# A change to a kernel

A Trainium2 kernel in raw Bass. Each change is traced through the code before it is run; then its result is given, and at the end why.

## The inputs

From the reference program:

~~~python
kernel_name = 'mk_sandwich_d2_jaxref_r8_29ce76'
~~~

The reference program's inputs, by name, type and shape:

~~~text
L0_attn_x: float32 [2, 2048, 128]
L0_attn_Wxproj: float32 [96, 128]
L0_attn_Wdt: float32 [1, 64]
L0_attn_bdt: float32 [1]
L0_attn_Wxs: float32 [16, 128]
L0_attn_A_log: float32 [1, 16]
L0_attn_Wout: float32 [128, 16]
L0_attn_Dp: float32 [128]
L0_ffn_Wg: float32 [8, 128]
L0_ffn_W1: float32 [8, 256, 128]
L0_ffn_W2: float32 [8, 128, 256]
L0_ffn_W3: float32 [8, 256, 128]
L1_attn_gamma: float32 [128]
L1_attn_w_q: float32 [128, 128]
L1_attn_w_kv: float32 [128, 256]
L1_attn_w_out: float32 [128, 128]
L1_ffn_Wg: float32 [8, 128, 512]
L1_ffn_Wu: float32 [8, 128, 512]
L1_ffn_Wd: float32 [8, 512, 128]
L1_ffn_Wr: float32 [128, 8]
~~~

## The kernel

This version passes the check below. Parts that the changes do not touch are left out, as marked.

~~~python
from contextlib import ExitStack
import numpy as np
import concourse.bass as bass
from concourse import mybir
from concourse.bass import ds
F32 = mybir.dt.float32
U32 = mybir.dt.uint32
I32 = mybir.dt.int32
BF16 = mybir.dt.bfloat16
ALU = mybir.AluOpType
ACT = mybir.ActivationFunctionType
AX = mybir.AxisListType
P = 128
NB, L, D = 2, 2048, 128
T = NB * L // P
TB = T // NB
CH = 4
J = TB // CH
W = J * P
NS = 16
E0, CAP, H0 = 8, NB * L // 8, 256
EPS = 1e-5
# ... lines 23 to 38 left out
LEAD = 1
ROWS = D + E0
XG = 12
class Tally:
    def __init__(self, eng, sem):
        self.eng, self.sem, self.base, self.i, self.per, self.k = eng, sem, 0, 0, 0, 0
# ... lines 45 to 50 left out
    def mark(self, ins):
        ins.then_inc(self.sem, 1)
        self.k += 1
        return self.k
    def wait(self, k=None):
        self.eng.wait_ge(self.sem, LEAD + self.i * self.per + (self.base + (self.k if k is None else k)))
def program(nc, inp, outs):
    with ExitStack() as ctx:
        def sb(name, shape, dt=F32):
            return ctx.enter_context(nc.sbuf_tensor(name, shape, dt))
        leading = []
        def sem(name):
            leading.append(ctx.enter_context(nc.semaphore(name)))
            return leading[-1]
        def sw_sem(name):
            return ctx.enter_context(nc.semaphore(name))
        bank = [ctx.enter_context(nc.psum_tensor(f"bank{i}", [P, 512], F32)) for i in range(8)]
# ... lines 68 to 70 left out
        y_dram = nc.dram_tensor("y_dram", [2 * T * P + NT * P + W, D], F32, kind="Internal").ap()
        CON = ("wa", "wxp", "wdt", "bdt", "alog", "wout", "dp", "ident", "wg0")
        LATER = ("blk", "tri", "bits", "low_bit", "quad", "spread", "pcol", "tile128", "emask", "wqkv", "gamma", "wo", "wr", "wo_t",
                 "sums_of", "pairs_of", "one_row", "form_main", "form_rest", "form_pair", "form_one", "mask_head", "tri128", "iota_t", "slot_pad", "choice128", "rev8")
        X = sb("X", [P, NB, CH, W])
        ident = sb("ident", [P, P])
        mhalf = sb("mhalf", [P, 16])
        ones = sb("ones", [P, P])
        arena = sb("arena", [P, 14336])
        def part(at, n, dt=F32):
            v = arena[:, at:at + n]
            return v if dt == F32 else v.bitcast(dt)
# ... lines 83 to 95 stand in the diff
        mv = sb("mv", [P, NB, J, 2])
# ... lines 97 to 111 stand in the diff
        x1T = sb("x1T", [P, NB, W])
        sT = sb("sT", [E0, NB, W])
        wg0 = sb("wg0", [P, E0])
        zero = sb("zero", [P, 4, D])
        blk = sb("blk", [P, P])
        tri = sb("tri", [P, P])
        bits = sb("bits", [P, ROUNDS + 1, 4], U32)
# ... lines 119 to 124 stand in the diff
        onesW = sb("onesW", [P, SEG])
        tile128_b = sb("tile128_b", [P, T], BF16)
        blk_b = sb("blk_b", [P, P], BF16)
        tri_b = sb("tri_b", [P, P], BF16)
# ... lines 129 to 132 left out
        step = sb("step", [P, 1], U32)
# ... lines 134 to 199 left out
        both = part(12032, 128, BF16).rearrange("p (e t) -> p e t", e=E1)
# ... lines 201 to 344 left out
        c_acc = [sw_sem(f"c_added_{k}") for k in range(4)]
        s_pch = sem("pool_chain")
        s_w1 = sem("ffn1_weights")
# ... lines 348 to 354 stand in the diff
        s_dvech = sem("dve_chain")
        s_actch = sem("act_chain")
        s_wdt = sem("wdt_product")
        s_wa = sem("wa_ready")
        s_ea = sem("exp_alog")
        a_var = sem("a_var")
        a_rstd = sem("a_rstd")
        a_xnmr = sem("a_shift")
        a_xn = sem("a_xn")
# ... lines 364 to 369 stand in the diff
        a_hc = sem("a_hc")
        a_y = sem("a_y")
        a_yvar = sem("a_y_var")
        a_yrstd = sem("a_y_rstd")
        a_ynmr = sem("a_y_shift")
        a_yn = sem("a_yn")
        a_x1var = sem("a_x1_var")
        a_x1rstd = sem("a_x1_rstd")
        a_x1n = sem("a_x1n")
        a_x1t_ps = sem("a_x1t_in_psum")
        a_x1t = sem("a_x1t")
        a_st_ps = sem("a_score_rows_in_psum")
        a_st = sem("a_score_rows")
# ... lines 383 to 391 stand in the diff
        def early(g, n):
            return isinstance(g.n, int) and g.n < n
        class Tile:
            def __init__(self, i, k):
                self.n, self.lap, self.ring, self.pair = 4 * i + k, i + k // 4, k % 4, k % 2
        def straight(count, step, lead, lag):
            for s in range(-lead, count + lag):
                step(lambda d: Tile(0, s + d) if 0 <= s + d < count else None)
        def pipeline(eng, count, step, lead, lag, chain=None, per=0):
            def alone(s):
                if chain:
                    chain.begin(0, 0)
                step(lambda d: Tile(0, s + d) if 0 <= s + d < count else None)
# ... lines 405 to 425 left out
        def groups(eng, step, lead, lag, first, chain=None, per=0):
# ... lines 427 to 447 left out
        SCORES = 16 * 2 * NB
# ... lines 449 to 454 left out
        Xv = X[:, :, :, :].rearrange("p b c (j d) -> p c b j d", j=J)
        @block.sync
        def _(sp):
# ... lines 458 to 462 left out
            for c in range(CH):
                for b in range(NB):
                    sp.dma_start(Xv[:, c, b], x_d[c, :, b]).then_inc(s_x[c], 16)
            for name in LATER:
                sp.dma_start(tiles[name][:], inp[name]).then_inc(s_later, 16)
            for c in range(CH):
                for b in range(NB):
                    sp.wait_ge(a_x1n, LEAD + c * 2 + b + 1)
                    sp.dma_start(row_d[c, b, :, :, 0:D], row[:, b]).then_inc(a_rowst, 16)
                for b in range(NB):
                    sp.wait_ge(a_st, LEAD + c * 2 + b + 1)
                    for h in range(2):
                        q = 2 * (CH * b + c) + h
                        sp.dma_start(srch[q:P:16, :], sT[:, b, h * SEG:(h + 1) * SEG]).then_inc(a_scst, 16)
            sp.wait_ge(a_rowst, LEAD + 32 * CH)
            sp.wait_ge(a_scst, LEAD + SCORES * CH)
# ... lines 479 to 483 left out
            for k in range(4):
                sp.wait_ge(c_acc[k], 16 * E0)
# ... lines 486 to 496 left out
            def store_rows(at):
                g = at(0)
                if g:
                    sp.wait_ge(q_row, LEAD + g.n + 1)
                    sp.dma_start(row3_d[ds(g.place, 1)].rearrange("o p j d -> (o p) j d"),
                                 row[:, g.b]).then_inc(q_rowst[g.b], 16)
            groups(sp, store_rows, 0, 0, 0)
            sp.wait_ge(f_weights, LEAD + 2)
            for u in range(2):
                sp.wait_ge(q_rowst[u], LEAD + 16 * CH)
# ... lines 507 to 521 left out
            sp.wait_ge(s_out, LEAD + 16 * NB * CH)
        @block.gpsimd
        def _(pool):
            nc.gpsimd.memset(mhalf[:], -0.5)
            nc.gpsimd.memset(ones[:], 1.0)
            nc.gpsimd.memset(carry[:], 0.0).then_inc(s_fill, 1)
            pool.wait_ge(s_fill, LEAD + 1)
            nc.gpsimd.memset(onesW[:], 1.0)
            nc.gpsimd.memset(zero[:], 0.0).then_inc(s_fill, 1)
# ... lines 531 to 547 stand in the diff
            pc = Tally(pool, s_pch)
            def pool_gate(n):
                pc.wait()
                pc.mark(nc.gpsimd.tensor_tensor(pgate[:, n:n + 1], ones[:, 0:1], ones[:, 0:1], ALU.add))
# ... lines 552 to 555 left out
            def gather0(e):
                pool.wait_ge(c_lst, LEAD + e + 1)
                for k in range(4):
# ... lines 559 to 561 left out
                    nc.gpsimd.indirect_dma_start(xg[:, n % XG], None, x1row_dram,
                                                 bass.IndirectOffsetOnAxis(ap=idx[:, e, k:k + 1].bitcast(U32), axis=0)
                                                 ).then_inc(c_xg[n % 8], 16)
            def add0(e):
# ... lines 566 to 568 left out
                for k in range(4):
                    n = 4 * e + k
                    pool.wait_ge(c_yw, LEAD + n + 1)
                    nc.gpsimd.indirect_dma_start(sum_dram, bass.IndirectOffsetOnAxis(ap=idx[:, e, k:k + 1].bitcast(U32),
                                                                                     axis=0),
# ... lines 574 to 580 left out
            def power(out, u, wait, n, done):
                pool.wait_ge(wait, LEAD + n)
                nc.gpsimd.tensor_tensor(out, ve[:, u], mhalf[:, 0:J], ALU.pow).then_inc(done, 1)
# ... lines 584 to 590 left out
            def key_pass(at):
# ... lines 592 to 598 left out
                if g:
                    power(rstd[:, g.b], g.b, d_xvar, g.n + 1, d_xrstd)
                    pool.wait_ge(d_xrstd, LEAD + g.n + 1)
                    nc.gpsimd.tensor_tensor(std_x2[:, g.b], ve[:, g.b], rstd[:, g.b], ALU.mult).then_inc(d_std, 1)
# ... lines 603 to 614 left out
            for u in range(2):
                pool.wait_ge(q_rowst[u], LEAD + 16 * CH)
            pool.wait_ge(f_wst, LEAD + 16)
            def route(at):
# ... lines 619 to 627 left out
                if o:
# ... lines 629 to 631 left out
                    nc.gpsimd.indirect_dma_start(y_dram, bass.IndirectOffsetOnAxis(ap=sidx1[:, o.n:o.n + 1].bitcast(U32),
                                                                                   axis=0),
                                                 yr[:, o.ring], None).then_inc(f_st[o.ring], 16)
            straight(NT, route, 3, 3)
            def last_factor(at):
# ... lines 637 to 640 left out
                at_least(pool, g_out, g.n - 1)
                pc.mark(nc.gpsimd.tensor_tensor(nmr[:, g.b], mv[:, g.b, :, 0], rstd[:, g.b], ALU.mult))
                pc.wait()
                nc.gpsimd.tensor_tensor(nmr[:, g.b], shift2[:, g.place], nmr[:, g.b], ALU.subtract).then_inc(g_nmr, 1)
            each_group(last_factor, 0)
        @block.scalar
        def _(act):
            ch = Tally(act, s_actch)
            tiles = dict(wa=wa, wxp=wxp, wdt=wdt, bdt=bdt, alog=negA, wout=wout, dp=dp, ident=ident, wg0=wg0)
            for name in CON:
                act.dma_start(tiles[name][:], inp[name]).then_inc(s_const, 16)
            for each in leading[2 * opening // 3:opening]:
                act.sem_inc(each, LEAD)
            act.wait_ge(s_alog, LEAD + 1)
# ... lines 655 to 706 stand in the diff
            act.wait_ge(c_mxps, LEAD + 2)
            nc.scalar.activation(base[:, 2:3], bank[4][:, 0:1], ACT.Copy, scale=-1.0).then_inc(c_ex, 1)
            act.wait_ge(c_ex, LEAD + 1)
            nc.scalar.activation(ex[:], srch[:], ACT.Exp, bias=base[:, 2:3]).then_inc(c_ex, 1)
            def places(e):
                act.wait_ge(c_hotb, LEAD + e + 1)
                at_least(act, c_lps, e - 1)
                nc.scalar.activation(oneB[:, e % 2, :, 0:16], hotB[:, e % 2], ACT.Copy, scale=pcol[:, 0:1]).then_inc(c_valp, 1)
# ... lines 715 to 717 left out
            nc.scalar.activation(wo_wr[:], bank[0][:, E1:2 * E1], ACT.Copy).then_inc(r_wr, 1)
            def move0(at):
                n, m, o = at(1), at(0), at(-1)
                if n:
# ... lines 722 to 724 left out
                    nc.scalar.activation(xgT[:, n.pair], bank[0][:, 0:P], ACT.Copy).then_inc(c_xt, 1)
# ... lines 726 to 728 left out
                if o:
# ... lines 730 to 732 left out
                    nc.scalar.activation(gT[:, o.pair], bank[4 + o.pair][:, 0:H0], ACT.Copy).then_inc(c_gt, 1)
# ... lines 734 to 743 left out
            def key_pass(at):
                g, m = at(1), at(0)
                def evict(j):
                    if m:
# ... lines 748 to 752 left out
                        nc.scalar.activation(kx[:, j, :, P + 1 + HALF:], qkv[:, NV:NKV].rearrange("p (h n) -> p h n", h=HD),
                                             ACT.Copy).then_inc(d_kv, 1)
                        nc.scalar.activation(vx[:, j, :, 1:], qkv[:, 0:NV].rearrange("p (h e) -> p h e", h=HD),
                                             ACT.Copy).then_inc(d_kv, 1)
# ... lines 757 to 759 left out
                if m:
                    act.wait_ge(d_qt, LEAD + m.n + 1)
                    nc.scalar.activation(qT[:, ds(m.place, 1)].rearrange("p o w -> p (o w)"), bank[7][:],
                                         ACT.Copy).then_inc(q_t, 1)
                evict(3)
                if g:
# ... lines 766 to 768 left out
                    normalise(lambda j: xn[:, g.b, j], tokens(g), g.b).then_inc(d_xn, 1)
# ... lines 770 to 772 left out
                    nc.scalar.activation(xnT[:, g.b], bank[0][:], ACT.Copy).then_inc(d_xt, 1)
            groups(act, key_pass, 1, 0, 2)
            def query_pass(at):
# ... lines 776 to 779 left out
                if m:
                    act.wait_ge(q_otps, LEAD + m.n + 1)
                    nc.scalar.activation(oT[:], bank[6][:], ACT.Copy).then_inc(q_ot, 1)
# ... lines 783 to 785 left out
                if l:
                    act.wait_ge(q_out, LEAD + 2 * l.n + 1)
                    nc.scalar.activation(outT[:, 0], bank[3][:], ACT.Copy).then_inc(q_num, 1)
                if n:
# ... lines 790 to 792 left out
                    nc.scalar.activation(pairs[:], bank[RISE[0]][:], ACT.Square, bias=one_row[:, 0:1]).then_inc(q_sq, 1)
            each_group(query_pass, 2)
            for q in range(len(QUARTERS)):
                act.wait_ge(r_one_hots, LEAD + 2 * q + 1)
                nc.scalar.activation(one_hi[:, q, 1].rearrange("p n t -> p (n t)"), one_hi[:, q, 0].rearrange("p n t -> p (n t)"),
                                     ACT.Copy, scale=pcol1[:, 0:1]).then_inc(r_places, 1)
                if q == 0:
                    act.wait_ge(r_choices, LEAD + 2)
                    nc.scalar.activation(top[:, 1], top[:, 1], ACT.Exp).then_inc(f_weights, 1)
            act.wait_ge(s_w1, LEAD + 32)
            act.wait_ge(r_lists, LEAD + 1)
            def move(at):
                k, m = at(2), at(0)
                if k:
# ... lines 807 to 809 left out
                    nc.scalar.activation(xrT[:, k.ring], bank[(0, 7)[k.pair]][:, 0:D], ACT.Copy).then_inc(f_xt, 1)
# ... lines 811 to 813 left out
                if k:
# ... lines 815 to 817 left out
                    nc.scalar.activation(wnow[:, k.pair], wgu[:, ds(e, 1)].rearrange("p o n -> p (o n)"),
                                         ACT.Copy).then_inc(f_w, 1)
            pipeline(act, NT, move, 2, 0)
            x_l = X[:].rearrange("p b c (j d) -> p (b c) j d", j=J)
            def finish(at):
# ... lines 823 to 825 left out
                for j in range(J):
                    last = nc.scalar.activation(x_l[:, g.place, j], x_l[:, g.place, j], ACT.Identity,
                                                bias=nmr[:, g.b, j:j + 1])
# ... lines 829 to 831 left out
        def _(dve):
            ch = Tally(dve, s_dvech)
            def stats(src, b, mean_var, out, ready):
                nc.vector.memset(gate[:], 0.0)
                for j in range(J):
                    last = nc.vector.bn_stats(st[:, b, j], src(j))
                ch.mark(last)
# ... lines 839 to 854 stand in the diff
            nc.vector.tensor_scalar(negA[:], negA[:], 85.0, None, ALU.min).then_inc(s_alog, 1)
            nc.vector.tensor_scalar(diagD[:], ident[:], dp[:, 0:1], None, ALU.mult)
            dve.wait_ge(s_ea, LEAD + 1)
            nc.vector.tensor_scalar(negA[:], negA[:], -1.0, None, ALU.mult)
# ... lines 859 to 919 stand in the diff
            def count(thr, out, junk):
                return nc.vector.tensor_scalar(junk[:], srch[:], thr.bitcast(F32), None, ALU.is_ge, ALU.add, accum_out=out)
            ch.begin(0, 0)
# ... lines 923 to 925 left out
            ch.mark(nc.vector.memset(step[:], 0))
            ch.wait()
            dve.wait_ge(a_scst, LEAD + SCORES * CH)
            count(step[:], cntb[:, 0:1], hit).then_inc(c_cnt, 1)
            nc.vector.tensor_reduce(cg[:, 3:4], srch[:], AX.X, ALU.max).then_inc(c_mx, 1)
            dve.wait_ge(c_tot, LEAD + 1)
            ch.mark(nc.vector.tensor_scalar(step[:].bitcast(I32), total[:, 0:1], float(CAP), -1.0, ALU.is_lt, ALU.mult))
            ch.wait()
            ch.mark(nc.vector.tensor_tensor(cand[:, 0], bits[:, 0], step[:].to_broadcast([P, 4]), ALU.bitwise_xor))
            ch.wait()
            def spread_max():
# ... lines 937 to 940 left out
                nc.vector.tensor_copy(mrow[:, 1].rearrange("p (e s) -> p e s", e=E0),
                                      mrow[:, 0, 0:E0].unsqueeze(2).to_broadcast([1, E0, 16])).then_inc(c_mx, 1)
# ... lines 943 to 959 left out
            count(cand[:, 1, 1:2], cntb[:, 0:1], hit).then_inc(c_cnt, 1)
# ... lines 961 to 1059 left out
            def stats1(src, u, ready):
# ... lines 1061 to 1071 left out
                if ready is not None:
                    last.then_inc(ready, 1)
# ... lines 1074 to 1076 left out
            def shift(u, wait, n, done):
                dve.wait_ge(wait, LEAD + n)
                nc.vector.scalar_tensor_tensor(nmr[:, u], mv[:, u, :, 0], -1.0, rstd[:, u], ALU.mult,
                                               ALU.mult).then_inc(done, 1)
# ... lines 1081 to 1093 left out
            def key_pass(at):
# ... lines 1095 to 1114 left out
                if g:
# ... lines 1116 to 1118 left out
                    for j in range(J):
                        xc = xl[:, ds(g.place, 1), j].rearrange("p o d -> p (o d)")
# ... lines 1121 to 1147 left out
            def do(ins):
                ch.mark(ins)
                ch.wait()
            def add_logits(m):
                ts = slice(J * m.place, J * m.place + J)
                nc.vector.tensor_tensor(tmp[:, 0:J], bank[6][:, 0:J * E1].rearrange("p (j e) -> p j e", j=J),
                                        rstd[:, m.b].unsqueeze(2).to_broadcast([P, J, E1]), ALU.mult).then_inc(q_lgc, 1)
# ... lines 1155 to 1169 left out
            def mix(m):
                for j in range(J):
                    xc = xl[:, m.place, j]
# ... lines 1173 to 1313 left out
            def finish(at):
                m, l = at(0), at(-1)
                if m:
                    dve.wait_ge(g_sum, LEAD + m.n + 1)
                    at_least(dve, g_nmr, m.n - 1)
# ... lines 1319 to 1321 left out
                if l:
                    dve.wait_ge(g_rstd, LEAD + l.n + 1)
                    for j in range(J):
                        last = nc.vector.scalar_tensor_tensor(xl[:, l.place, j], bank[l.n][:, j * P:(j + 1) * P],
                                                              rstd[:, l.b, j:j + 1], xl[:, l.place, j], ALU.mult, ALU.add)
                    last.then_inc(g_x, 1)
            each_group(finish, 1)
        @block.tensor
        def _(pe):
            for each in leading[opening:] + leading[0:opening // 3]:
                pe.sem_inc(each, LEAD)
# ... lines 1333 to 1379 stand in the diff
                nc.tensor.matmul(bank[7][:, 0:columns], blk_b[:], cntb[:, 0:columns], start=True, stop=True).then_inc(c_tot, 1)
            total(0, 1)
            nc.tensor.matmul(bank[0][:, 0:E1], ones[:], wr[:], start=True, stop=True).then_inc(r_wr, 1)
            pe.wait_ge(c_mx, LEAD + 1)
            nc.tensor.transpose(bank[3][0:1, 0:P], cg[:, 3:4], ident[:]).then_inc(c_mxps, 1)
            for r in range(ROUNDS):
                total(r + 1, 3)
                if r == 2:
                    pe.wait_ge(c_mx, LEAD + 2)
                    nc.tensor.matmul(bank[4][:, 0:1], mrow[:, 1], ones[0:1, 0:1], start=True, stop=True).then_inc(c_mxps, 1)
# ... lines 1390 to 1402 left out
            nc.tensor.matmul(bank[6][:, 8:16], ones[:], wst[:, 1], start=True, stop=True).then_inc(c_mxps, 1)
# ... lines 1404 to 1425 left out
            def experts0(at):
# ... lines 1427 to 1429 left out
                if n:
# ... lines 1431 to 1433 left out
                    nc.tensor.transpose(bank[0][:, 0:P], xg[:, n.n % XG, 0:D], ident[:]).then_inc(c_xtps, 1)
# ... lines 1435 to 1463 left out
            def key_pass(at):
# ... lines 1465 to 1471 left out
                def accumulate(a, j):
                    if a:
                        pe.wait_ge(d_prod, LEAD + J * a.n + (j + 1))
                        pe.wait_ge(d_kv, LEAD + 2 * (J * a.n + j) + 2)
                        for g_ in range(2):
                            for q in range(4):
                                h = HEAD_AT[g_][q]
                                last = nc.tensor.matmul(bank[3 + a.b][32 * q:32 * q + DH + 1, g_ * NF:(g_ + 1) * NF],
                                                        vx[:, j, h, 0:DH + 1], kx[:, j, h, 0:NF], start=False, stop=False,
                                                        skip_group_check=True)
# ... lines 1482 to 1504 left out
            def form_state():
# ... lines 1506 to 1511 left out
                for b in range(NB):
                    pe.wait_ge(d_sumsT, LEAD + b + 1)
                    rest = sumsT[0:NR, b, 1]
                    nc.tensor.matmul(bank[3 + b][:, 0:2 * P], form_main[:], sumsT[:, b, 0], start=True, stop=False,
                                     skip_group_check=True)
# ... lines 1517 to 1526 left out
            def query_pass(at):
                n, l, m = at(0), at(-1), at(-2)
                def rise(which):
                    for c, h in enumerate(ROUND[which]):
                        s_ = slice(32 * (h // 2), 32 * (h // 2) + 32)
# ... lines 1532 to 1557 left out
                if l:
                    for turn in range(2):
                        for u in range(2):
                            half = slice(64 * u, 64 * u + 64)
                            k_ = (turn + u + 1) % 2
                            last = nc.tensor.matmul(bank[3 + u][:], state_x[half, l.b, k_],
                                                    qT[half, l.place] if k_ else pairs[half], start=False, stop=(turn == 1),
                                                    skip_group_check=True)
# ... lines 1566 to 1608 left out
            def experts(at):
                n, m, o = at(2), at(0), at(-1)
                if n:
# ... lines 1612 to 1614 left out
                    nc.tensor.transpose(bank[(0, 7)[n.pair]][:, 0:D], xr[:, n.ring, 0:D], ident[:]).then_inc(f_xtps, 1)
                if m:
# ... lines 1617 to 1620 left out
                    for first, done in ((1, f_gate), (3, f_up)):
# ... lines 1622 to 1625 left out
                        last.then_inc(done, 1)
# ... lines 1627 to 1643 left out
def kernel(**inputs):
# ... lines 1645 to 1648 left out
    wa = np.zeros((D, NB, P), np.float32)
# ... lines 1650 to 1652 left out
    wout = np.zeros((32, NB, D), np.float32)
# ... lines 1654 to 1693 left out
    form_pair[0, 32] = 1
    arrays = {
        "x": g["L0_attn_x"].reshape(T * P, D),
        "wa": wa,
# ... lines 1698 to 1705 stand in the diff
        "blk": np.kron(np.eye(E0), np.ones((16, 16))).astype(np.float32),
        "tri": np.kron(np.eye(E0), np.triu(np.ones((16, 16)), 1)).astype(np.float32),
        "bits": np.repeat(np.array([[[0, 1 << low, 2 << low, 3 << low] for low in range(29, 0, -2)] + [[0, 1, 0, 0]]],
                                   np.uint32), P, axis=0),
        "low_bit": np.repeat(2.0 ** np.arange(29, 0, -2, dtype=np.float32)[None], P, axis=0),
        "quad": np.tile(np.kron(np.eye(4), np.ones((1, 4))), (P // 4, 1)).astype(np.float32),
        "spread": np.repeat(np.eye(32, dtype=np.float32), 4, axis=1),
        "pcol": np.arange(P, dtype=np.float32)[:, None],
        "tile128": np.repeat(P * np.arange(T, dtype=np.float32)[None], P, axis=0),
        "emask": np.repeat(np.eye(E0, dtype=np.float32), 16, axis=0),
        "w13": np.concatenate([g["L0_ffn_W1"], g["L0_ffn_W3"]], axis=1).transpose(2, 0, 1),
# ... lines 1717 to 1748 left out
~~~

## The check

Each version is built for the chip and then run in the instruction-level simulator with its race detector on. The run must end, and the outputs must be finite and agree with the reference within bounds. A version can fail by a data race, a semaphore race, a deadlock, NaN or inf, wrong values, a read of memory that it has not written, or a refusal by the build. The simulator fills memory that was never written with NaN and refuses most reads of bytes that still belong to an earlier tile.

## Change 1, to the kernel above

~~~diff
--- before.py
+++ after.py
@@ -83,13 +83,14 @@
         arena2 = sb("arena2", [P, 2848])
         def small(at, n):
             return arena2[:, at:at + n]
-        az, ez, lz, rz, dz, dtt, abar, bx, hh, hc = (arena[0:32, k * W:(k + 1) * W] for k in range(10))
+        az, ez, lz, rz, dz, dtt, abar, bx, hh, hc, cst = (arena[:, k * W:(k + 1) * W] for k in range(11))
+        decay = az
         wa = sb("wa", [P, NB, P])
         wxp = sb("wxp", [64, P])
         wdt = sb("wdt", [64, NS])
         bdt = sb("bdt", [32, 1])
-        negA = sb("negA", [32, 1])
-        wout = sb("wout", [32, NB, P])
+        negA = sb("negA", [P, 1])
+        wout = sb("wout", [P, NB, P])
         dp = sb("dp", [P, 1])
         diagD = sb("diagD", [P, P])
         st = sb("st", [P, NB, J, 6])
@@ -97,15 +98,12 @@
         ve = sb("ve", [P, NB, J])
         rstd = sb("rstd", [P, NB, J])
         nmr = sb("nmr", [P, NB, J])
-        mvx = sb("mvx", [P, NB, J, 2])
-        vex = sb("vex", [P, NB, J])
-        rstdx = sb("rstdx", [P, NB, J])
-        nmrx = sb("nmrx", [P, NB, J])
         xnf = sb("xnf", [P, 2, 2 * W])
         xn = xnf[:, 0].rearrange("p (b j d) -> p b j d", b=NB, j=J)
-        xnTA = part(10 * W, 2 * NB * W).rearrange("p (u b w) -> p u b w", u=2, b=NB)
+        xnA = xnf[:].rearrange("p u (b j d) -> p u b j d", b=NB, j=J)
+        xnTA = part(11 * W, CH * NB * W).rearrange("p (c b w) -> p c b w", c=CH, b=NB)
         xnT = xnf[:, 1].rearrange("p (b w) -> p b w", b=NB)
-        carry = sb("carry", [32, 1])
+        carry = sb("carry", [P, 1])
         gate = sb("gate", [P, 1])
         yn = sb("yn", [P, NB, J, P])
         row = sb("row", [P, NB, J, D])
@@ -119,6 +117,10 @@
         low_bit = sb("low_bit", [P, ROUNDS])
         srch = sb("srch", [P, SEG])
         hit = sb("hit", [P, SEG])
+        mvx = hit[:, 0:64].rearrange("p (c b j s) -> p c b j s", c=CH, b=NB, j=J)
+        vex, rstdx, nmrx = (hit[:, 64 + 32 * k:96 + 32 * k].rearrange("p (c b j) -> p c b j", c=CH, b=NB) for k in range(3))
+        mvy = hit[:, 160:176].rearrange("p (b j s) -> p b j s", b=NB, j=J)
+        vey, rstdy, nmry = (hit[:, 176 + 8 * k:184 + 8 * k].rearrange("p (b j) -> p b j", b=NB) for k in range(3))
         eq = sb("eq", [P, SEG])
         rank = sb("rank", [P, SEG])
         sel = sb("sel", [P, SEG])
@@ -348,7 +350,7 @@
         s_w0 = sem("ffn0_weights")
         opening = len(leading)
         s_const = sem("const_loaded")
-        s_alog = sem("alog_loaded")
+        s_alog = sem("alog_clipped")
         s_x = [sem(f"x_loaded_{c}") for c in range(CH)]
         s_later = sem("later_constants_loaded")
         s_fill = sem("constants_filled")
@@ -364,6 +366,7 @@
         a_xt_ps = sem("a_xt_in_psum")
         a_xt = sem("a_xt")
         a_proj = sem("a_proj")
+        a_abs = sem("a_magnitudes")
         a_lz = sem("a_softplus_parts")
         a_dt = sem("a_dt")
         a_bar = sem("a_bar")
@@ -383,9 +386,8 @@
         a_rowst = sem("a_rows_stored")
         a_scst = sem("a_scores_stored")
         s_out = sem("out_stored")
-        def chunks(step):
-            for c in range(-2, CH):
-                step(c)
+        PROJ = (2, 7)
+        YBANK = ((3, 4), (2, 7))
         def at_least(eng, signal, n):
             if n > 0:
                 eng.wait_ge(signal, LEAD + n)
@@ -531,17 +533,15 @@
             for each in leading[opening // 3:2 * opening // 3]:
                 pool.sem_inc(each, LEAD)
             pool.wait_ge(s_fill, LEAD + 2)
-            def factors(c):
-                for b in range(NB):
-                    if c + 2 < CH:
-                        pool.wait_ge(a_var, LEAD + (c + 2) * 2 + b + 1)
-                        nc.gpsimd.tensor_tensor(rstdx[:, b], vex[:, b], mhalf[:, 0:J], ALU.pow).then_inc(a_rstd, 1)
-                for var, done in ((a_yvar, a_yrstd), (a_x1var, a_x1rstd)):
+            for c in range(CH):
+                for b in range(NB):
+                    pool.wait_ge(a_var, LEAD + c * 2 + b + 1)
+                    nc.gpsimd.tensor_tensor(rstdx[:, c, b], vex[:, c, b], mhalf[:, 0:J], ALU.pow).then_inc(a_rstd, 1)
+            for c in range(CH):
+                for var, of, factor, done in ((a_yvar, vey, rstdy, a_yrstd), (a_x1var, ve, rstd, a_x1rstd)):
                     for b in range(NB):
-                        if c >= 0:
-                            pool.wait_ge(var, LEAD + c * 2 + b + 1)
-                            nc.gpsimd.tensor_tensor(rstd[:, b], ve[:, b], mhalf[:, 0:J], ALU.pow).then_inc(done, 1)
-            chunks(factors)
+                        pool.wait_ge(var, LEAD + c * 2 + b + 1)
+                        nc.gpsimd.tensor_tensor(factor[:, b], of[:, b], mhalf[:, 0:J], ALU.pow).then_inc(done, 1)
             for t in range(T // 4):
                 pool.dma_start(sum_dram.rearrange("(t k p) d -> t p k d", p=P, k=4)[t], zero[:]).then_inc(c_zst, 16)
             pool.wait_ge(c_zst, 16 * T // 4)
@@ -655,52 +655,46 @@
             nc.scalar.activation(negA[:], negA[:], ACT.Exp).then_inc(s_ea, 1)
             act.wait_ge(s_fill, LEAD + 1)
             ch.begin(0, 0)
-            def map_a(c):
-                if 0 <= c + 1 < CH:
-                    act.wait_ge(a_dt, LEAD + c + 2)
-                    at_least(act, a_hc, c + 1)
-                    nc.scalar.activation(abar[:], dz[:], ACT.Exp).then_inc(a_bar, 1)
-                for b in range(NB):
-                    if c >= 0:
+            for c in range(CH + 2):
+                for b in range(NB):
+                    if c < CH:
+                        act.wait_ge(a_xnmr, LEAD + c * 2 + b + 1)
+                        at_least(act, a_xt_ps, (c - 2) * 2 + b + 1)
+                        for j in range(J):
+                            last = nc.scalar.activation(xnA[:, c % 2, b, j], Xv[:, c, b, j], ACT.Identity,
+                                                        bias=nmrx[:, c, b, j:j + 1], scale=rstdx[:, c, b, j:j + 1])
+                        last.then_inc(a_xn, 1)
+                for b in range(NB):
+                    if 1 <= c <= CH:
+                        act.wait_ge(a_xt_ps, LEAD + (c - 1) * 2 + b + 1)
+                        nc.scalar.activation(xnTA[:, c - 1, b], bank[b][:], ACT.Copy).then_inc(a_xt, 1)
+                if c >= 2:
+                    act.wait_ge(a_proj, LEAD + c - 1)
+                    nc.scalar.activation(az[32 * (c - 2):32 * (c - 1)], bank[PROJ[c % 2]][0:32, :], ACT.Abs,
+                                         bias=bdt[:, 0:1]).then_inc(a_abs, 1)
+            act.wait_ge(a_abs, LEAD + CH)
+            ch.mark(nc.scalar.activation(ez[:], az[:], ACT.Exp, scale=-1.0))
+            ch.wait()
+            nc.scalar.activation(lz[:], ez[:], ACT.Ln, bias=ones[:, 0:1]).then_inc(a_lz, 1)
+            act.wait_ge(a_dt, LEAD + CH + 1)
+            nc.scalar.activation(abar[:], dz[:], ACT.Exp).then_inc(a_bar, 1)
+            for c in range(CH + 1):
+                for b in range(NB):
+                    if c < CH:
                         act.wait_ge(a_ynmr, LEAD + c * 2 + b + 1)
                         for j in range(J):
-                            last = nc.scalar.activation(yn[:, b, j], bank[3 + b][:, j * P:(j + 1) * P], ACT.Identity,
-                                                        bias=nmr[:, b, j:j + 1], scale=rstd[:, b, j:j + 1])
+                            last = nc.scalar.activation(yn[:, b, j], bank[YBANK[c % 2][b]][:, j * P:(j + 1) * P], ACT.Identity,
+                                                        bias=nmry[:, b, j:j + 1], scale=rstdy[:, b, j:j + 1])
                         last.then_inc(a_yn, 1)
-                for b in range(NB):
-                    if c + 2 < CH:
-                        act.wait_ge(a_xnmr, LEAD + (c + 2) * 2 + b + 1)
-                        at_least(act, a_xt_ps, (c + 1) * 2 + b + 1)
-                        for j in range(J):
-                            last = nc.scalar.activation(xn[:, b, j], Xv[:, c + 2, b, j], ACT.Identity,
-                                                        bias=nmrx[:, b, j:j + 1], scale=rstdx[:, b, j:j + 1])
-                        last.then_inc(a_xn, 1)
-                for b in range(NB):
-                    if c + 2 < CH:
-                        act.wait_ge(a_xt_ps, LEAD + (c + 2) * 2 + b + 1)
-                        at_least(act, a_y, (c + 1) * 2)
-                        nc.scalar.activation(xnTA[:, c % 2, b], bank[b][:], ACT.Copy).then_inc(a_xt, 1)
-                if c + 2 < CH:
-                    act.wait_ge(a_proj, LEAD + c + 3)
-                    at_least(act, a_dt, c + 2)
-                    z = bank[2][0:32, :]
-                    ch.mark(nc.scalar.activation(az[:], z, ACT.Abs, bias=bdt[:, 0:1]))
-                    nc.scalar.activation(rz[:], z, ACT.Relu, bias=bdt[:, 0:1])
-                    ch.wait()
-                    ch.mark(nc.scalar.activation(ez[:], az[:], ACT.Exp, scale=-1.0))
-                    ch.wait()
-                    nc.scalar.activation(lz[:], ez[:], ACT.Ln, bias=ones[0:32, 0:1]).then_inc(a_lz, 1)
-                for b in range(NB):
-                    if c >= 0:
-                        act.wait_ge(a_x1t_ps, LEAD + c * 2 + b + 1)
-                        at_least(act, a_st_ps, c * 2)
+                if c:
+                    for b in range(NB):
+                        act.wait_ge(a_x1t_ps, LEAD + (c - 1) * 2 + b + 1)
+                        at_least(act, a_st_ps, (c - 2) * 2 + b + 1)
                         nc.scalar.activation(x1T[:, b], bank[5 + b][:], ACT.Copy).then_inc(a_x1t, 1)
-                for b in range(NB):
-                    if c >= 0:
-                        act.wait_ge(a_st_ps, LEAD + c * 2 + b + 1)
-                        at_least(act, a_scst, SCORES * c)
+                    for b in range(NB):
+                        act.wait_ge(a_st_ps, LEAD + (c - 1) * 2 + b + 1)
+                        at_least(act, a_scst, SCORES * (c - 1))
                         nc.scalar.activation(sT[:, b], bank[b][0:E0, :], ACT.Copy).then_inc(a_st, 1)
-            chunks(map_a)
             ch.end(1)
             act.wait_ge(r_wr, LEAD + 1)
             nc.scalar.activation(wr_mean[:], bank[0][:, 0:E1], ACT.Copy, scale=-1.0 / D).then_inc(r_wr, 1)
@@ -839,16 +833,15 @@
                 ch.wait()
                 nc.vector.memset(gate[:], 0.0)
                 for j in range(J):
-                    last = nc.vector.bn_aggr(mean_var[:, b, j], st[:, b, j])
+                    last = nc.vector.bn_aggr(mean_var[:, j], st[:, b, j])
                 ch.mark(last)
                 ch.wait()
-                nc.vector.tensor_scalar(out[:, b], mean_var[:, b, :, 1], EPS, None, ALU.add).then_inc(ready, 1)
+                nc.vector.tensor_scalar(out, mean_var[:, :, 1], EPS, None, ALU.add).then_inc(ready, 1)
             ch.begin(0, 0)
             def first_stats(c):
-                for b in range(NB):
-                    dve.wait_ge(s_x[c], LEAD + 32)
-                    at_least(dve, a_xn, (c - 1) * 2 + b + 1)
-                    stats(lambda j: Xv[:, c, b, j], b, mvx, vex, a_var)
+                dve.wait_ge(s_x[c], LEAD + 32)
+                for b in range(NB):
+                    stats(lambda j: Xv[:, c, b, j], b, mvx[:, c, b], vex[:, c, b], a_var)
             dve.wait_ge(s_out, LEAD + 0)
             first_stats(0)
             dve.wait_ge(s_const, LEAD + 16 * len(CON))
@@ -859,61 +852,74 @@
             dve.wait_ge(s_wdt, LEAD + 1)
             nc.vector.tensor_copy(wa[:, 0, 0:NS], bank[7][:, 0:NS])
             nc.vector.tensor_copy(wa[:, 1, NS:2 * NS], bank[7][:, 0:NS]).then_inc(s_wa, 1)
-            PJ = bank[2]
-            def vector_a(c):
-                if -1 <= c < CH - 2:
-                    first_stats(c + 2)
-                if 0 <= c + 1 < CH:
-                    dve.wait_ge(a_lz, LEAD + c + 2)
-                    ch.mark(nc.vector.tensor_scalar(dz[:], ez[:], 1.0, 1.0, ALU.add, ALU.subtract))
-                    ch.wait()
-                    ch.mark(nc.vector.tensor_tensor(dz[:], ez[:], dz[:], ALU.subtract))
-                    ch.wait()
-                    ch.mark(nc.vector.tensor_tensor(dz[:], dz[:], lz[:], ALU.add))
-                    ch.wait()
-                    ch.mark(nc.vector.tensor_tensor(dtt[:], dz[:], rz[:], ALU.add))
-                    ch.wait()
-                    nc.vector.tensor_scalar(dz[:], dtt[:], negA[:, 0:1], -200.0, ALU.mult, ALU.max).then_inc(a_dt, 1)
-                if c >= 0:
+            def parts(c):
+                dve.wait_ge(a_proj, LEAD + c + 1)
+                proj, s_ = bank[PROJ[c % 2]], slice(32 * c, 32 * c + 32)
+                nc.vector.tensor_scalar(rz[s_], proj[0:32, :], bdt[:, 0:1], 0.0, ALU.add, ALU.max)
+                ch.mark(nc.vector.tensor_copy(bx[s_], proj[32:64, :]))
+                nc.vector.tensor_copy(cst[s_], proj[64:96, :])
+                ch.wait()
+                nc.vector.tensor_tensor(bx[s_], bx[s_], proj[96:128, :], ALU.mult).then_inc(a_dt, 1)
+            def do(ins):
+                ch.mark(ins)
+                ch.wait()
+            for c in range(CH + 2):
+                if 1 <= c < CH:
+                    first_stats(c)
+                if c >= 2:
+                    parts(c - 2)
+                for b in range(NB):
+                    if c < CH:
+                        dve.wait_ge(a_rstd, LEAD + c * 2 + b + 1)
+                        nc.vector.scalar_tensor_tensor(nmrx[:, c, b], mvx[:, c, b, :, 0], -1.0, rstdx[:, c, b], ALU.mult,
+                                                       ALU.mult).then_inc(a_xnmr, 1)
+            nc.vector.memset(carry[0:32], 0.0)
+            dve.wait_ge(a_dt, LEAD + CH)
+            dve.wait_ge(a_lz, LEAD + 1)
+            do(nc.vector.tensor_scalar(dz[:], ez[:], 1.0, 1.0, ALU.add, ALU.subtract))
+            do(nc.vector.tensor_tensor(dz[:], ez[:], dz[:], ALU.subtract))
+            do(nc.vector.tensor_tensor(dz[:], dz[:], lz[:], ALU.add))
+            do(nc.vector.tensor_tensor(dtt[:], dz[:], rz[:], ALU.add))
+            nc.vector.tensor_scalar(dz[:], dtt[:], negA[:, 0:1], -200.0, ALU.mult, ALU.max).then_inc(a_dt, 1)
+            do(nc.vector.tensor_tensor(bx[:], bx[:], dtt[:], ALU.mult))
+            dve.wait_ge(a_bar, LEAD + 1)
+            do(nc.vector.tensor_tensor_scan(hh[:], abar[:], bx[:], 0.0, ALU.mult, ALU.add))
+            do(nc.vector.tensor_tensor_scan(decay[:], abar[:], zero[:].rearrange("p k d -> p (k d)"), 1.0, ALU.mult, ALU.add))
+            do(nc.vector.tensor_copy(carry[32:64], hh[0:32, W - 1:W]))
+            for c in (1, 2):
+                s_, n_ = slice(32 * c, 32 * c + 32), slice(32 * c + 32, 32 * c + 64)
+                do(nc.vector.scalar_tensor_tensor(carry[n_], decay[s_, W - 1:W], carry[s_, 0:1], hh[s_, W - 1:W], ALU.mult,
+                                                  ALU.add))
+            do(nc.vector.scalar_tensor_tensor(hh[:], decay[:], carry[:, 0:1], hh[:], ALU.mult, ALU.add))
+            nc.vector.tensor_tensor(hc[:], hh[:], cst[:], ALU.mult).then_inc(a_hc, 1)
+            def rows(c, b):
+                dve.wait_ge(a_x1rstd, LEAD + c * 2 + b + 1)
+                at_least(dve, a_rowst, c * 32)
+                at_least(dve, a_x1t_ps, (c - 1) * 2 + b + 1)
+                for j in range(J):
+                    last = nc.vector.tensor_scalar(row[:, b, j], Xv[:, c, b, j], mv[:, b, j, 0:1], rstd[:, b, j:j + 1],
+                                                   ALU.subtract, ALU.mult)
+                last.then_inc(a_x1n, 1)
+            def y_shift(c, b):
+                dve.wait_ge(a_yrstd, LEAD + c * 2 + b + 1)
+                nc.vector.scalar_tensor_tensor(nmry[:, b], mvy[:, b, :, 0], -1.0, rstdy[:, b], ALU.mult,
+                                               ALU.mult).then_inc(a_ynmr, 1)
+            for c in range(CH + 1):
+                if c < CH:
                     for b in range(NB):
                         dve.wait_ge(a_y, LEAD + c * 2 + b + 1)
-                        stats(lambda j: bank[3 + b][:, j * P:(j + 1) * P], b, mv, ve, a_yvar)
-                    for b in range(NB):
-                        dve.wait_ge(a_yrstd, LEAD + c * 2 + b + 1)
-                        nc.vector.scalar_tensor_tensor(nmr[:, b], mv[:, b, :, 0], -1.0, rstd[:, b], ALU.mult,
-                                                       ALU.mult).then_inc(a_ynmr, 1)
-                for b in range(NB):
-                    if c + 2 < CH:
-                        dve.wait_ge(a_rstd, LEAD + (c + 2) * 2 + b + 1)
-                        at_least(dve, a_xn, (c + 1) * 2 + b + 1)
-                        nc.vector.scalar_tensor_tensor(nmrx[:, b], mvx[:, b, :, 0], -1.0, rstdx[:, b], ALU.mult,
-                                                       ALU.mult).then_inc(a_xnmr, 1)
-                if 0 <= c + 1 < CH:
-                    ch.mark(nc.vector.tensor_tensor(bx[:], dtt[:], PJ[32:64, :], ALU.mult))
-                    ch.wait()
-                    ch.mark(nc.vector.tensor_tensor(bx[:], bx[:], PJ[96:128, :], ALU.mult))
-                    ch.wait()
-                    dve.wait_ge(a_bar, LEAD + c + 2)
-                    ch.mark(nc.vector.tensor_tensor_scan(hh[:], abar[:], bx[:], carry[:, 0:1], ALU.mult, ALU.add))
-                    ch.wait()
-                    nc.vector.tensor_copy(carry[:], hh[:, W - 1:W])
-                    at_least(dve, a_y, (c + 1) * 2)
-                    nc.vector.tensor_tensor(hc[:], hh[:], PJ[64:96, :], ALU.mult).then_inc(a_hc, 1)
-                if c >= 0:
-                    for b in range(NB):
+                        stats(lambda j: bank[YBANK[c % 2][b]][:, j * P:(j + 1) * P], b, mvy[:, b], vey[:, b], a_yvar)
+                for b in range(NB):
+                    if c:
+                        rows(c - 1, b)
+                    if c < CH:
+                        y_shift(c, b)
+                for b in range(NB):
+                    if c < CH:
                         dve.wait_ge(a_yn, LEAD + c * 2 + b + 1)
                         xc = Xv[:, c, b]
-                        ch.mark(nc.vector.tensor_tensor(xc, xc, yn[:, b], ALU.add))
-                        ch.wait()
-                        stats(lambda j: Xv[:, c, b, j], b, mv, ve, a_x1var)
-                    for b in range(NB):
-                        dve.wait_ge(a_x1rstd, LEAD + c * 2 + b + 1)
-                        at_least(dve, a_rowst, c * 32)
-                        for j in range(J):
-                            last = nc.vector.tensor_scalar(row[:, b, j], Xv[:, c, b, j], mv[:, b, j, 0:1],
-                                                           rstd[:, b, j:j + 1], ALU.subtract, ALU.mult)
-                        last.then_inc(a_x1n, 1)
-            chunks(vector_a)
+                        do(nc.vector.tensor_tensor(xc, xc, yn[:, b], ALU.add))
+                        stats(lambda j: Xv[:, c, b, j], b, mv[:, b], ve[:, b], a_x1var)
             ch.end(1)
             dve.wait_ge(s_later, LEAD + 16 * len(LATER))
             total = bank[7]
@@ -1333,47 +1339,61 @@
             pe.wait_ge(s_const, LEAD + 16 * len(CON))
             nc.tensor.matmul(bank[7][:, 0:NS], wxp[:], wdt[:], start=True, stop=True).then_inc(s_wdt, 1)
             pe.wait_ge(s_wa, LEAD + 1)
-            def products_a(c):
-                def outputs(b):
-                    if 0 <= c + 1 < CH:
-                        pe.wait_ge(a_hc, LEAD + c + 2)
-                        at_least(pe, a_yn, (c + 1) * 2)
-                        for j in range(J):
-                            y = bank[3 + b][:, j * P:(j + 1) * P]
-                            nc.tensor.matmul(y, xnTA[:, (c + 1) % 2, b, j * P:(j + 1) * P], diagD[:], start=True, stop=False)
-                            last = nc.tensor.matmul(y, hc[:, j * P:(j + 1) * P], wout[:, b], start=False, stop=True)
-                        last.then_inc(a_y, 1)
-                for b in range(NB):
-                    if c + 2 < CH:
-                        pe.wait_ge(a_xn, LEAD + (c + 2) * 2 + b + 1)
-                        at_least(pe, a_st, c * 2)
-                        at_least(pe, a_xt, (c + 2) * 2)
-                        for j in range(J):
-                            last = nc.tensor.transpose(bank[b][:, j * P:(j + 1) * P], xn[:, b, j], ident[:])
-                        last.then_inc(a_xt_ps, 1)
+            def turn(c):
+                for b in range(NB):
+                    pe.wait_ge(a_xn, LEAD + c * 2 + b + 1)
+                    at_least(pe, a_xt, (c - 1) * 2 + b + 1)
+                    for j in range(J):
+                        last = nc.tensor.transpose(bank[b][:, j * P:(j + 1) * P], xnA[:, c % 2, b, j], ident[:])
+                    last.then_inc(a_xt_ps, 1)
+            def project(c):
+                at_least(pe, a_abs, c - 1)
+                at_least(pe, a_dt, c - 1)
+                for b in range(NB):
+                    pe.wait_ge(a_xt, LEAD + c * 2 + b + 1)
+                    last = nc.tensor.matmul(bank[PROJ[c % 2]][:], wa[:, b], xnTA[:, c, b], start=(b == 0), stop=(b == NB - 1))
+                last.then_inc(a_proj, 1)
+            for c in range(CH + 1):
+                if c < CH:
+                    turn(c)
+                if c:
+                    project(c - 1)
+            def skips(c):
+                at_least(pe, a_abs, CH if c % 2 else 0)
+                at_least(pe, a_dt, CH if c % 2 else 0)
+                for b in range(NB):
+                    at_least(pe, a_yn, (c - 2) * 2 + b + 1)
+                    for j in range(J):
+                        nc.tensor.matmul(bank[YBANK[c % 2][b]][:, j * P:(j + 1) * P], xnTA[:, c, b, j * P:(j + 1) * P], diagD[:],
+                                         start=True, stop=False, skip_group_check=True)
+            def outputs(c):
+                s_ = slice(32 * c, 32 * c + 32)
+                for b in range(NB):
+                    for j in range(J):
+                        last = nc.tensor.matmul(bank[YBANK[c % 2][b]][:, j * P:(j + 1) * P], hc[s_, j * P:(j + 1) * P],
+                                                wout[s_, b], start=False, stop=True, skip_group_check=True)
+                    last.then_inc(a_y, 1)
+            def scores(c):
+                for b in range(NB):
+                    pe.wait_ge(a_x1n, LEAD + c * 2 + b + 1)
+                    at_least(pe, a_x1t, (c - 1) * 2 + b + 1)
+                    for j in range(J):
+                        last = nc.tensor.transpose(bank[5 + b][:, j * P:(j + 1) * P], row[:, b, j], ident[:])
+                    last.then_inc(a_x1t_ps, 1)
+                for b in range(NB):
+                    pe.wait_ge(a_x1t, LEAD + c * 2 + b + 1)
+                    at_least(pe, a_st, (c - 1) * 2 + b + 1)
+                    nc.tensor.matmul(bank[b][0:E0, :], wg0[:], x1T[:, b], start=True, stop=True).then_inc(a_st_ps, 1)
+            skips(0)
+            skips(1)
+            pe.wait_ge(a_hc, LEAD + 1)
+            outputs(0)
+            outputs(1)
+            for c in range(CH):
+                scores(c)
                 if c + 2 < CH:
-                    at_least(pe, a_hc, c + 2)
-                    for b in range(NB):
-                        pe.wait_ge(a_xt, LEAD + (c + 2) * 2 + b + 1)
-                        last = nc.tensor.matmul(bank[2][:], wa[:, b], xnTA[:, c % 2, b], start=(b == 0), stop=(b == NB - 1))
-                    last.then_inc(a_proj, 1)
-                outputs(0)
-                outputs(1)
-                for b in range(NB):
-                    if c >= 0:
-                        pe.wait_ge(a_x1n, LEAD + c * 2 + b + 1)
-                        at_least(pe, a_x1t, c * 2)
-                        for j in range(J):
-                            last = nc.tensor.transpose(bank[5 + b][:, j * P:(j + 1) * P], row[:, b, j], ident[:])
-                        last.then_inc(a_x1t_ps, 1)
-                for b in range(NB):
-                    if c >= 0:
-                        pe.wait_ge(a_x1t, LEAD + c * 2 + b + 1)
-                        if c + 2 < CH:
-                            pe.wait_ge(a_xt, LEAD + (c + 2) * 2 + b + 1)
-                        at_least(pe, a_st, c * 2)
-                        nc.tensor.matmul(bank[b][0:E0, :], wg0[:], x1T[:, b], start=True, stop=True).then_inc(a_st_ps, 1)
-            chunks(products_a)
+                    skips(c + 2)
+                    outputs(c + 2)
             pe.wait_ge(s_later, LEAD + 16 * len(LATER))
             def total(r, columns):
                 pe.wait_ge(c_cnt, LEAD + r + 2)
@@ -1698,8 +1718,8 @@
         "wxp": wxp[:64],
         "wdt": np.repeat(g["L0_attn_Wdt"].T, NS, axis=1),
         "bdt": np.repeat(g["L0_attn_bdt"][None], 32, axis=0),
-        "alog": np.concatenate([g["L0_attn_A_log"].T] * NB, axis=0),
-        "wout": wout,
+        "alog": np.concatenate([g["L0_attn_A_log"].T] * (NB * CH), axis=0),
+        "wout": np.concatenate([wout] * CH, axis=0),
         "dp": g["L0_attn_Dp"][:, None],
         "ident": np.eye(P, dtype=np.float32),
         "wg0": g["L0_ffn_Wg"].T,
~~~

### Trace

1. The diff in order.
 - Arena views: `az` to `hc` widen from 32 to 128 partitions, `cst` is added, `decay = az`, and `negA`, `wout` and `carry` grow to P.
 - `mvx`, `vex`, `rstdx`, `nmrx` move into `hit[:, 0:160]`; new `mvy`, `vey`, `rstdy`, `nmry` sit in `hit[:, 160:200]`. `xnTA` holds four chunks at 11*W.
 - Semaphore `a_abs` is added; `PROJ = (2, 7)`, `YBANK = ((3, 4), (2, 7))`.
 - Pool: all `a_rstd` factors come first, then the y and x1 factors per chunk.
 - ACT: a normalise/transpose/Abs phase, one Exp/Ln/Exp, then the yn/x1T/sT phase.
 - DVE: `stats` signature, `parts`, two scans over 128 partitions, a carry chain, `rows`, `y_shift`.
 - PE: `turn`, `project`, `skips`, `outputs`, `scores`.
 - Host: `alog` and `wout` repeated for CH.

2. Sizes. T = 32, TB = 16, J = 4, W = 512. `cst` ends at 11*512 = 5632; `xnTA` adds 4*2*512 = 4096 and ends at 9728, inside 14336. `xnf` holds 2*2*512 columns, which `xnA` covers exactly. The new names in `hit` end at column 176+24 = 200; `mvx` needs 4*2*4*2 = 64 and each of the three others 32. `alog` has 16*2*4 = 128 rows and `wout` 32*4 = 128, matching the tiles.

3. First phase, can it deadlock? PE runs turn(0), turn(1), project(0), turn(2), project(1), and so on. ACT at c=1 makes xn(1) and then evicts chunk 0; turn(1) waits `a_xt` b+1, which that eviction gives after xn(1), itself needing only `a_xnmr`. ACT at c=2 makes xn(2), which needs DVE at c=2 to finish parts(0), which needs `a_proj` LEAD+1 from project(0). That needs only chunk 0's evictions, made at ACT c=1. At c=5 ACT and DVE take project(3). No cycle.

4. Counts. `a_dt` gets 4 from `parts` and one from the dz line, 5 in all; ACT waits LEAD + CH + 1 = LEAD+5. `a_abs` reaches 4. project(2) waits `a_abs` 1 and `a_dt` 1, so both readers of bank 2 are done before it is rewritten. Apart from the LEAD that PE adds with `sem_inc`, every increment on each of these comes from one engine.

5. Are first writes in place? `zero` is filled by Pool before `s_fill` LEAD+2; Pool waits on that before any `a_rstd`, and DVE waits `a_rstd`, so the scan reads written bytes. `carry[0:32]` is memset on DVE after those waits; 32:64 comes from `hh[0:32]`, 64:96 and 96:128 from c = 1 and 2. All 128 rows are filled before the final `carry[:, 0:1]` read, with `do` waiting between. `decay` overwrites `az` after `a_bar`, which ACT raises after its read of `az`.

6. Operands. In `carry[n_], decay[s_], carry[s_], hh[s_]` the SBUF inputs all start in quadrant c; only the output is in the next, so the hang condition for two SBUF inputs in different quadrants does not arise. `bx[s_]` with `proj[96:128]` has one PSUM input. `hc[s_]` and `wout[s_, b]` share starts 0, 32, 64 and 96, legal row positions.

7. Do ACT and DVE meet in one bank? ACT reads `bank[PROJ[c % 2]][0:32, :]` after `a_proj` LEAD+c-1; DVE reads `proj[0:32, :]` for `rz` after the same count. Nothing orders these two reads. The old code put DVE's reads behind `a_lz`, and that wait has gone. The Trainium skill's PSUM page counts two engines reading one bank and quadrant together as a collision. No bytes are changed by either, so an ordinary data-race rule has nothing to report; whether this check flags read against read is not settled by the printed lines. It stays a possible fault.

8. Second phase. PE runs skips(0), skips(1), outputs(0), outputs(1), scores(0), skips(2), outputs(2), ... DVE at c=1 has a_y of chunk 1 before rows(0), so scores(0) gets `a_x1n`; ACT at c=1 evicts x1T(0) after yn(1), whose `a_ynmr` comes from DVE c=1. DVE at c=2 needs outputs(2), which follows scores(0) and `a_yn` of chunk 0. At c=4 only rows(3), x1T and sT remain. No cycle. `row` is protected by `a_rowst` c*32 and `a_x1t_ps`; `nmry` of chunk c is written after DVE waited `a_yn` of c-1.

9. Accumulation in the y banks. Old order per j: diagD product with `start=True`, then at once the `wout` product with `start=False`. New order: `skips(0)` issues, for bank 3, j = 0, 1, 2, 3 all with `start=True`, on columns 0:128, 128:256, 256:384, 384:512; `outputs(0)` comes afterwards with `start=False`.

10. Does a later start harm an earlier j? The PSUM page states that a first-in-group matmul clears the written bits of the whole 2 KiB bank over the quadrants it writes, without touching data. Each product has M = 128, so all four quadrants are cleared. j=0 sets bits on 0:128; j=1 clears them and sets 128:256; j=2 clears those; j=3 leaves bits only on 384:512. The data of all four stays.

11. `outputs(0)` on bank 3: for j = 0 the bits on columns 0:128 are clear, so the `hc` product overwrites the diagD term. j = 1 and 2 likewise. Only j = 3 adds. The same happens in bank 4, in banks 2 and 7 for chunk 1, and again for chunks 2 and 3. `skip_group_check=True` on both calls takes away the group objection; it does not change the bits. No memset or other PE write restores them between.

12. Consequence: for three of every four 128-token tiles the Dp * xn term vanishes from y. `bn_stats` and the yn normalisation then act on a finite but different vector, xc receives it, and rows, scores and expert choice follow from it. Nothing here makes NaN, since the overwriting product is finite and EPS guards the factor.

13. Weighing. The lost skip term is certain on every schedule, because PE writes land in issue order. The unordered reads of the projection bank come earlier in time but depend on the checker treating read against read as a conflict. Space, deadlock and unwritten reads close. The forecast is finite wrong values, with the bank conflict as the rival outcome.

Verdict before the run: it gives wrong values (chance of passing: 7 in 100).

### Result

The version failed with a data race.

~~~text
PsumBankConflict: PSUM bank conflict (core 0): Activation READ(bank2) and the earlier DVE READ(bank2) both use PSUM bank 2, partitions 0-31, and nothing orders them: the earlier instruction is DVE instruction #110 and engine Activation is only synchronized with DVE instructions through #109.
Prior Instruction I-3137 : DVE TensorScalarPtr wait:S[a_proj]>=4 out=[dt.float32@arena_set+919040:[[14336, 32], [1, 512]]] in=[dt.float32@bank2_set:[[512, 32], [1, 512]], dt.float32@bdt_set:[[1, 32], [1, 1]], 0] op0=AluOpType.add reverse0=False op1=AluOpType.max reverse1=False apply_transpose=False is_tensor_scalar_addr=False is_scalar_tensor_tensor=False is_tensor_tensor_scan=False negate_second_output=False 
Current Instruction I-1622 : ACT Activation wait:S[a_proj]>=4 out=[dt.float32@arena_set+917504:[[14336, 32], [1, 512]]] in=[dt.float32@bank2_set:[[512, 32], [1, 512]], dt.float32@bdt_set:[[1, 32], [1, 1]], 1, 0] func=ActivationFunctionType.Abs  update:S[a_magnitudes]++1
~~~

## Trying a fix

Step 7 found this: both I-3137 (`rz`) and I-1622 (`Abs`) wait only for `a_proj` 4, chunk 2 in bank 2; ACT knows DVE through #109, not #110. ACT must follow `a_dt`. Steps 9 to 11's lost bits, a separate fault, are mended in `skips`.

~~~diff
--- before.py
+++ after.py
@@ -671,4 +671,5 @@
                 if c >= 2:
                     act.wait_ge(a_proj, LEAD + c - 1)
+                    act.wait_ge(a_dt, LEAD + c - 1)
                     nc.scalar.activation(az[32 * (c - 2):32 * (c - 1)], bank[PROJ[c % 2]][0:32, :], ACT.Abs,
                                          bias=bdt[:, 0:1]).then_inc(a_abs, 1)
@@ -1366,5 +1367,5 @@
                     for j in range(J):
                         nc.tensor.matmul(bank[YBANK[c % 2][b]][:, j * P:(j + 1) * P], xnTA[:, c, b, j * P:(j + 1) * P], diagD[:],
-                                         start=True, stop=False, skip_group_check=True)
+                                         start=(j == 0), stop=False, skip_group_check=True)
             def outputs(c):
                 s_ = slice(32 * c, 32 * c + 32)
~~~

`parts(c - 2)` raises `a_dt` to c - 1 after its last bank read, so `Abs` follows it. DVE's `parts` does not wait on that `Abs`, so no cycle arises; the opposite wait would close one through `a_xnmr`. With one start per bank, j = 1 to 3 overwrite under clear bits and `outputs` adds to all four. The remaining risk is a left-out arena load or whether the simulator clears the whole bank. Chance of passing: 80 in 100.

The patched version passed the check.

The run confirms that the two edits together pass; the patched version was not run on a chip. The `a_dt` wait cures the fault. For chunks 2 and 3 it gives up the overlap of `Abs` with the `bx` and `cst` reads, since `a_dt` rides on the last product. "ACT must follow `a_dt`" is too strong: DVE could wait on `a_abs` if `parts` moved below the `a_xnmr` loop. `start=(j == 0)` was not tested alone.

## Why change 1 failed

The message and the PSUM page of the Trainium skill give the rule: two engines that use one bank and quadrant at the same time collide, reads included. The page measured wrong data and status 1004 for overlapping ScalarE and VectorE reads, so a run on a chip can return wrong data. The base kernel was safe because only ACT read partitions 0-31, for both Abs and Relu; DVE's projection reads used partitions 32-127 and waited for `a_lz` besides.

The trace in hindsight. Step 7 found the pair and then left it open: "whether this check flags read against read is not settled by the printed lines". The check's list does not name a PSUM bank conflict, yet the page's words on reads against reads pointed to one, and the race detector reported it as a data race.

Its "Nothing orders these two reads" is too wide. For chunks 0 and 1, ACT at c = 2 and 3 first waits for `a_xnmr` of chunk c, which DVE raises after `parts(c - 2)`. At c = 4 and 5 `if c < CH` is false and that link goes, so chunk 3 in bank 7 has the same gap, which the same wait closes.

Step 13 ranked a later fault first. The written-bit reasoning of steps 9 to 12 stands by the PSUM page's zero-region rule, though the run reported only the bank conflict and showed no values.

To carry over. When a change lets a second engine read or write a PSUM bank, check that a chain of waits orders each such access against the other engine's reads and writes of the same bank and quadrant, on the last loop trips too, where conditional blocks drop waits that ordered the earlier trips.
